# A change to a kernel

A Trainium2 kernel in raw Bass. Each change is traced through the code before it is run; then its result is given, and at the end why.

## The inputs

The reference program's inputs, by name, type and shape:

~~~text
x: float32 [3125, 256]
src: int32 [50000]
dst: int32 [50000]
edge_attr_16: float32 [50000, 16]
edge_type_3: int32 [50000]
node_type_6: int32 [3125]
L0_gnn_Wk: float32 [6, 256, 256]
L0_gnn_bk: float32 [6, 256]
L0_gnn_Wq: float32 [6, 256, 256]
L0_gnn_bq: float32 [6, 256]
L0_gnn_Wv: float32 [6, 256, 256]
L0_gnn_bv: float32 [6, 256]
L0_gnn_relation_pri: float32 [3, 8]
L0_gnn_Wa: float32 [3, 32, 32]
L0_gnn_Wm: float32 [3, 32, 32]
L0_gnn_ln_g: float32 [256]
L0_gnn_ln_b: float32 [256]
L0_mix_Wqkv: float32 [768, 256]
L0_mix_ln1_g: float32 [256]
L0_mix_ln1_b: float32 [256]
L0_mix_W1: float32 [256, 256]
L0_mix_b1: float32 [256]
L0_mix_W2: float32 [256, 256]
L0_mix_b2: float32 [256]
L0_mix_ln2_g: float32 [256]
L0_mix_ln2_b: float32 [256]
L0_ffn_attention_mask: float32 [8, 1, 1, 128]
L0_ffn_wr: float32 [256, 1]
L0_ffn_br: float32 [1]
L0_ffn_w1: float32 [256, 1024]
L0_ffn_b1: float32 [1024]
L0_ffn_w2: float32 [1024, 256]
L0_ffn_b2: float32 [256]
~~~

## The kernel

This version passes the check below. Parts that the changes do not touch are left out, as marked.

~~~python
from contextlib import ExitStack
import numpy as np
import concourse.bass as bass
import concourse.mybir as mybir
F32 = mybir.dt.float32
I32 = mybir.dt.int32
BF16 = mybir.dt.bfloat16
ALU = mybir.AluOpType
ACT = mybir.ActivationFunctionType
AX = mybir.AxisListType.X
ds = bass.ds
P = 128
N, D = 3125, 256
C = D // P
H, DK = 8, 32
NTY, ETY = 6, 3
# ... lines 17 to 22 left out
EG = 4
BT = 2 * EG
NB = -(-E // (P * BT))
ET = NB * BT
NG = ET // EG
NHG = 2 * NG
RING = 7
RING_BIG = RING - 1
QRING = 4
WN = 21
KW = WN * ETY
# ... lines 34 to 56 left out
def build(nc, a, out):
# ... lines 58 to 67 left out
    with ExitStack() as ctx:
# ... lines 69 to 75 left out
            def take(self, *shape):
                n = int(np.prod(shape))
                v = self.t[:, self.at:self.at + n]
                self.at += n
                assert self.at <= self.size, self.at
                if len(shape) == 2:
                    return v.rearrange("p (a b) -> p a b", b=shape[1])
                if len(shape) == 3:
                    return v.rearrange("p (a b c) -> p a b c", b=shape[1], c=shape[2])
                if len(shape) == 4:
                    return v.rearrange("p (a b c d) -> p a b c d", b=shape[1], c=shape[2], d=shape[3])
                return v
        ident = sb("ident", [P, P])
# ... lines 89 to 120 left out
        big = Arena("big", NG * C * 2 * KW + RING_BIG * EG * 2 * D)
        edge = Arena("edge", 7808)
# ... lines 123 to 145 left out
        slot_i = big.take(NS).bitcast(I32)
        slot_j = big.take(NS)
        typ_i = big.take(P).bitcast(I32)
        typ_t = big.take(P)
        is_ty = big.take(NTY, NT)
        before_ty = big.take(NTY, NT)
        total_ty = big.take(NTY, NT)
        scan = [big.take(NTY, NT) for _ in range(2)]
        tiles_i = big.take(NTY).bitcast(I32)
        tiles_f = big.take(NTY)
        start_f = big.take(NTY + 1)
        pos_f = big.take(NT)
        tile_i, lane_i = big.take(NT).bitcast(I32), big.take(NT).bitcast(I32)
        tile_f, lane_f = big.take(NT), big.take(NT)
        pad_f, slot_f, empty_f = (big.take(NS) for _ in range(3))
        stats = big.take(NT, 6)
        mv_all = big.take(NT, 2)
        var_all = big.take(NT)
        rstd_all = big.take(NT)
        slot_ty = big.take(NS)
        slot_tyi = big.take(NS).bitcast(I32)
        from_i = big.take(NS).bitcast(I32)
        to_i = big.take(NS).bitcast(I32)
        xs_at = big.at
        xs = big.take(2, D)
        xT_s = big.take(2, D)
        kmin = big.take(2, D)
        kexp = big.take(2, D)
        kf = big.take(2, D)
        state = edge.take(C, D + 1)
        stateT = edge.take(C, C * P)
        nmr_all = edge.take(NT)
        xg = edge.take(2, D)
        xgT = edge.take(2, D)
        wq = edge.take(2, C * D)
        qT = edge.take(2, C * P)
        mix_end = big.at
        big.reset(mix_at)
        qmin = big.take(2, D)
        qexp = big.take(2, D)
        qf = big.take(2, D)
        tx = big.take(2, D)
        xh = big.take(2, D)
        x1T = big.take(3, D)
        hT = big.take(2, D)
        assert big.at <= rel_end
        big.reset(xs_at)
        x2m = big.take(2, D)
        mo = big.take(2, D)
        den = big.take(2, H)
        sts, mvs, rss = big.take(4, 6), big.take(4, 2), big.take(4, 2)
        nmr = big.take(2)
        x1g = big.take(3, D)
        assert big.at <= mix_end
        tab_at = edge.at
        lane_of = edge.take(NT, P // 2).rearrange("p a b -> p (a b)").bitcast(BF16).rearrange("p (t m) -> p t m", m=P)
        slot_of_node = edge.take(NT, NS).rearrange("p a b -> p (a b)").bitcast(BF16).rearrange("p (t m) -> p t m", m=2 * NS)
        in_tile = edge.take(NT, NS)
        edge.reset(tab_at)
        tab_kv = edge.take(2, 2 * D)
        tab_q = edge.take(2, ETY * D)
        xr = edge.take(2, D)
        edge.reset()
        big.reset()
        ustore = big.take(NG, C, 2 * KW)
        kv_at = big.at
        kv = big.take(RING_BIG, EG, 2 * D)
        kv_slots = [kv[:, s, :, :] for s in range(RING_BIG)] + [wmix[:, :].rearrange("p (k d) -> p k d", k=EG)]
        ohT = edge.take(2, 2 * P)
        dist = edge.take(2 * P)
        oneh = edge.take(RING, 2, P)
        qwin = edge.take(QRING, D)
# ... lines 218 to 224 stand in the diff
        edge.reset()
        big.reset()
        fb_s = big.take(ET, H)
        fb_s3 = big.take(ET, TH)
        fb_qi = big.take(ET).bitcast(I32)
        fb_idx = big.take(BT).bitcast(I32)
        fb_idq = big.take(BT).bitcast(I32)
        big.reset(kv_at + 2 * EG * 2 * D)
        fb_q = big.take(BT, D)
        fb_f = big.take(ET)
        fb_in = big.take(ET)
        big.reset(kv_at + 4 * EG * 2 * D)
        fb_w = big.take(ET, H)
        fb_acc = big.take(C, KW + 1)
        fb_iota = big.take(KW + 1)
        fb_off = big.take(1)
        fb_m = big.take(TH)
        fb_mT = big.take(1)
        big.reset(kv_at)
        fb_v = big.take(BT, D)
        fb_oh = big.take(BT, KW + 1)
        rows_c = edge.take(NT, D)
        selT = edge.take(C, ETY, P)
        sel96 = edge.take(TH)
        mneg = edge.take(1)
        fexp = edge.take(NB)
        fz = edge.take(NB)
        ftot = edge.take(2)
        fac = edge.take(NB)
        base_p = edge.take(2, 2)
        slot_p, in_p, tail_f = (edge.take(2) for _ in range(3))
        tail_i = edge.take(2).bitcast(I32)
        node_f, last_f, cnt_f, is_head, no_row = (edge.take(NT) for _ in range(5))
        node_i3, last_i, cnt_i = (edge.take(NT).bitcast(I32) for _ in range(3))
        edge.reset()
        big.reset(kv_at)
        fw1 = big.take(C, F)
        fw2 = big.take(FJ, D)
        stg = [big.take(C, ETY, UN * RW) for _ in range(2)]
        keep = big.take(2, UN // CG, D)
        fsp = big.take(C, ETY, NG)
        same_h, same_t = big.take(2, NHG), big.take(2, NHG)
        junk = big.take(NHG)
        step_f = big.take(NHG)
        zrow = big.take(D)
        base_f = dstf[:, 0:NHG + 1]
        heads, tails, total = wqT, w1T, w2T
        big.reset()
        cols_c = big.take(C, NP)
        ga, xn = big.take(GR, D), big.take(GR, D)
        gb = big.take(3, D)
        x3 = big.take(XR, D)
        xo2 = big.take(D)
        fh = big.take(2, FJ, GT * P)
        sm3, mv3, rs3 = big.take(3, 6), big.take(3, 2), big.take(3, 2)
        sm4, mv4, rs4 = big.take(3, 6), big.take(3, 2), big.take(3, 2)
        tri3 = big.take(P)
        limit, room = big.take(1), big.take(1)
        digits_i, cand_i, bits_i = (big.take(15).bitcast(I32) for _ in range(3))
        flip_i, top_i, digit_i, theta_i = (big.take(1).bitcast(I32) for _ in range(4))
        reach = big.take(15, NT)
        counts, enough = big.take(15), big.take(15)
        marks = big.take(2, NT)
        ahead = big.take(NT)
        run = [big.take(NT) for _ in range(2)]
        assert big.at <= kv_at
        psum = ctx.enter_context(nc.psum_tensor("ps", [P, 8 * 512], F32))
        ps = [psum[:, i * 512:(i + 1) * 512] for i in range(8)]
        hslot = [psum[:, i * 1024:(i + 1) * 1024] for i in range(2)]
        stage_sems, stage_no, settled = [], [0], [None]
        def sem(name):
            stage_sems.append(nc.alloc_semaphore(name=f"s{stage_no[0]}_{name}"))
            return stage_sems[-1]
# ... lines 298 to 318 left out
        def seen(eng, event, tile, unit=1):
            if tile is not None and isinstance(event, list):
                eng.wait_ge(event[tile.k], unit * (tile.i + 1))
            elif tile is not None:
# ... lines 323 to 341 left out
        def at_least(eng, event, count):
            if count > 0:
                eng.wait_ge(event, count)
# ... lines 345 to 389 left out
        with nc.Block() as block:
            @block.sync
            def _(sp):
# ... lines 393 to 444 left out
                def load_x(t):
                    if t is None:
# ... lines 447 to 470 left out
            def _(pool):
# ... lines 472 to 479 left out
                c(pool.memset(ident[:, :], 0.0))
                c(pool.affine_select(out=ident[:, :], in_=ident[:, :], compare_op=ALU.not_equal, fill=1.0, base=0,
# ... lines 482 to 490 left out
                pool.tensor_copy(identb[:, :], ident[:, :])
# ... lines 492 to 532 left out
                def load(t):
                    if t is None:
# ... lines 535 to 541 left out
                def store_kv(t):
                    if t is None:
# ... lines 544 to 546 left out
                def store_q(t):
                    if t is None:
# ... lines 549 to 552 left out
                def roots(t, ready, done, n):
                    if t is None:
# ... lines 555 to 559 left out
                def gained(t):
                    if t is None:
# ... lines 562 to 581 left out
            def _(act):
# ... lines 583 to 594 left out
                def front(t):
# ... lines 596 to 598 left out
                    act.activation(cols[:, :, t * P:(t + 1) * P], chunks(ps[t % 2][:, 0:D]), ACT.Copy).then_inc(cols_done, 1)
                front(0)
                for t in range(NT):
                    front(t + 1)
                    act.wait_ge(k_ps, t + 1)
                    at_least(act, exp_done, t - 1)
                    act.activation(kmin[:, t % 2, :], ps[2 + t % 2][:, 0:D], ACT.Relu, scale=-1.0).then_inc(min_done, 1)
                    at_least(act, kf_done, t - 1)
# ... lines 607 to 613 left out
                for ch in range(C):
                    ins = act.activation(state[:, ch, :], ps[5 + ch][:, 0:D + 1], ACT.Copy)
                ins.then_inc(s_state, 1)
                def turn_in(t):
                    if t is None:
# ... lines 619 to 621 left out
                    act.activation(xgT[:, t.k, :], ps[0][:, 0:D], ACT.Copy).then_inc(g_Tc, 1)
                def weights(t):
                    if t is None:
# ... lines 625 to 628 left out
                    act.activation(wq[:, t.k, :].rearrange("p (c o) -> p c o", c=C),
                                   wall[:, ds(ty, 1), :, 2 * D:3 * D].rearrange("p a c o -> p (a c) o"), ACT.Copy
                                   ).then_inc(g_w, 1)
                def q_out(t):
                    if t is None:
# ... lines 634 to 636 left out
                    for ch in range(C):
                        ins = act.activation(tab_q[:, t.k, :].rearrange("p (t c n) -> p t c n", c=C, n=P)[:, :, ch, :],
                                             ps[3 + ch][:, 0:ETY * P].rearrange("p (t n) -> p t n", t=ETY),
                                             ACT.Copy)
# ... lines 641 to 645 left out
                act.activation(stateT.rearrange("p c k -> p (c k)"), ps[4][:, :], ACT.Copy).then_inc(s_state, 1)
                turn_in(Tile(0, 0, NS))
                act.wait_ge(s_vec, 16 * N_VEC)
                def centre(t):
                    if t is None:
# ... lines 651 to 656 left out
                def elu(t):
                    if t is None:
# ... lines 659 to 665 left out
                def affine(t):
                    if t is None:
# ... lines 668 to 674 left out
                def gelu(t):
                    if t is None:
# ... lines 677 to 693 left out
            def _(pe):
                pe.wait_ge(s_const, 1)
                pe.wait_ge(s_tyf, 1)
                pe.transpose(ps[7][:, 0:NT], typ_t[0:NT, :], ident[0:NT, 0:NT]).then_inc(s_tyT, 1)
# ... lines 698 to 701 left out
                def front(t):
# ... lines 703 to 705 left out
                    at_least(pe, cols_done, t - 1)
                    for ch in range(C):
                        ins = pe.transpose(ps[t % 2][:, ch * P:(ch + 1) * P], rows[:, t, ch * P:(ch + 1) * P], ident[:, :])
# ... lines 709 to 718 left out
                def turn_edges(j, turn):
                    pe.wait_ge(s_rawf, 1)
                    at_least(pe, s_edge, turn)
                    for b in range(ERAW):
                        r = min(P, ET - b * P)
                        ins = pe.transpose(ps[7][:, b * P:b * P + r], rawf[0:r, j, b * P:(b + 1) * P], ident[0:r, 0:r])
# ... lines 725 to 727 left out
                for t in range(NT):
# ... lines 729 to 731 left out
                    at_least(pe, kf_done, t - 1)
# ... lines 733 to 759 left out
                def turn_in(t):
                    if t is None:
# ... lines 762 to 764 left out
                    for ch in range(C):
                        ins = pe.transpose(ps[0][:, ch * P:(ch + 1) * P], xg[:, t.k, ch * P:(ch + 1) * P], ident[:, :])
                    ins.then_inc(g_T, 1)
                def by_type(t):
                    if t is None:
# ... lines 770 to 778 left out
                def keys_values(t):
                    if t is None:
# ... lines 781 to 790 left out
                def queries(t):
                    if t is None:
# ... lines 793 to 800 left out
                for xc in range(C):
                    for ch in range(C):
                        ins = pe.transpose(ps[4][:, (xc * C + ch) * P:(xc * C + ch + 1) * P], state[:, ch, xc * P:(xc + 1) * P],
                                           ident[:, :])
# ... lines 805 to 815 left out
                def mix_q(t):
                    if t is None:
# ... lines 818 to 824 left out
                def mix_t(t):
                    if t is None:
# ... lines 827 to 835 left out
                def mix_h(t):
                    if t is None:
# ... lines 838 to 847 left out
                def mix_turn(t):
                    if t is None:
# ... lines 850 to 853 left out
                    for ch in range(C):
                        ins = pe.transpose(ps[6][:, ch * P:(ch + 1) * P], xh[:, t.k, ch * P:(ch + 1) * P], ident[:, :])
                    ins.then_inc(m_T, 1)
                def mix_y(t):
                    if t is None:
# ... lines 859 to 880 left out
            def _(dve):
# ... lines 882 to 1003 left out
                for t in range(NT):
                    at_least(dve, acc_done, t - 1)
# ... lines 1006 to 1059 left out
                def kv_out(t):
                    if t is None:
# ... lines 1062 to 1069 left out
                def q_bias_in(t, ty):
                    if t is None:
                        return
                    seen(dve, g_qp, t.at(-2))
                    seen(dve, g_q, t)
                    settle(dve)
                    dve.tensor_tensor(qT[:, t.k, :].rearrange("p (o n) -> p o n", n=P),
                                      ps[0][:, 0:C * P].rearrange("p (o n) -> p o n", n=P),
                                      q_bias[:, ds(ty, 1), :].rearrange("p a (o n) -> p (a o) n", n=1)
                                      .to_broadcast([P, C, P]), ALU.add).then_inc(g_qc, 1)
                dve.wait_ge(s_w, 64)
                cm = Chain(dve, vmx)
                def shift(t):
                    if t is None:
                        return
                    seen(dve, m_r1, t)
                    seen(dve, m_xh, t.at(-2))
                    dve.scalar_tensor_tensor(nmr[:, t.k:t.k + 1], mvs[:, t.k, 0:1], -1.0, rss[:, t.k, 0:1], ALU.mult, ALU.mult
                                             ).then_inc(m_rs, 1)
                def elu(t):
                    if t is None:
                        return
                    seen(dve, m_t, t.at(-2))
                    seen(dve, m_exp, t)
                    dve.scalar_tensor_tensor(qf[:, t.k, :], ps[2][:, 0:D], 0.0, qexp[:, t.k, :], ALU.max, ALU.add
                                             ).then_inc(m_kf, 1)
                def attend(t):
                    if t is None:
                        return
                    t3d = ps[5][:, 0:C * 132].rearrange("p (c m) -> p c m", c=C)
                    seen(dve, m_t, t)
                    seen(dve, m_xh, t.at(-2))
                    cm(dve.tensor_scalar(den[:, t.k, :].rearrange("p (c h) -> p c h", c=C), t3d[:, :, P:P + 4], EPS_ATTN, None,
                                         ALU.add))
                    cm(dve.reciprocal(den[:, t.k, :], den[:, t.k, :]))
                    cm(dve.tensor_tensor(tx[:, t.k, :].rearrange("p (c h d) -> p c h d", c=C, d=DK),
                                         t3d[:, :, 0:P].rearrange("p c (h d) -> p c h d", d=DK),
                                         den[:, t.k, :].rearrange("p (c h d) -> p c h d", c=C, d=1).to_broadcast([P, C, 4, DK]),
                                         ALU.mult))
                    cm(dve.tensor_tensor(tx[:, t.k, :], tx[:, t.k, :], rows[:, t.t, :], ALU.add))
                    cm(dve.bn_stats(sts[:, t.k, :], tx[:, t.k, :]))
                    dve.bn_aggr(mvs[:, t.k, :], sts[:, t.k, :]).then_inc(m_tx, 1)
                def residual(t):
                    if t is None:
                        return
                    seen(dve, m_y, t)
                    seen(dve, m_out, t.at(-2))
                    seen(dve, m_xg, t)
                    cm(dve.tensor_tensor(x2m[:, t.k, :], ps[6][:, 0:D], x1g[:, t.t % 3, :], ALU.add))
                    cm(dve.tensor_tensor(x2m[:, t.k, :], x2m[:, t.k, :], vecs["L0_mix_b2"][:, :], ALU.add))
                    cm(dve.bn_stats(sts[:, 2 + t.k, :], x2m[:, t.k, :]))
                    dve.bn_aggr(mvs[:, 2 + t.k, :], sts[:, 2 + t.k, :]).then_inc(m_c, 1)
                def finish(t):
                    if t is None:
                        return
                    seen(dve, m_c, t)
                    cm(dve.scalar_tensor_tensor(x2m[:, t.k, :], x2m[:, t.k, :], mvs[:, 2 + t.k, 0:1], vecs["L0_mix_ln2_g"][:, :],
                                                ALU.subtract, ALU.mult))
                    seen(dve, m_xin, t, 16)
                    cm(dve.tensor_tensor(xr[:, t.k, :], xr[:, t.k, :], vecs["L0_mix_ln2_b"][:, :], ALU.add))
                    seen(dve, m_r2, t)
                    seen(dve, m_st, t.at(-2), 16)
                    dve.scalar_tensor_tensor(mo[:, t.k, :], x2m[:, t.k, :], rss[:, 2 + t.k, 0:1], xr[:, t.k, :],
                                             ALU.mult, ALU.add).then_inc(m_out, 1)
                for s in range(NS + 1):
                    t, m = Tile(s // 2, s % 2, NS), Tile(s // 2, s % 2, NT)
                    residual(m.at(-5))
                    ty = kv_out(t.at(0))
                    elu(m.at(0))
                    q_bias_in(t.at(0), ty)
                    attend(m.at(-1))
                    finish(m.at(-5))
                    shift(m.at(-1))
# ... lines 1143 to 1151 stand in the diff
                "totals", "weights"))
            s_ed, s_zk = sem("edge_consts"), sem("totals_kept")
            vd, pd = sem("edge_step"), sem("edge_pool_step")
            fb_a, fb_b, fb_c, fb_d, fb_e, fb_f1, fb_g = (sem(n) for n in (
                "fb_index", "fb_rows", "fb_scores", "fb_v_kept", "fb_maxima", "fb_spread", "fb_totals"))
            fb_h, fb_i, fb_j, fb_k, fb_l, fb_v1, fb_v2, fb_v3 = (sem(n) for n in (
                "fb_v_in", "fb_messages", "fb_sums", "fb_added", "fb_row_index", "fb_step", "fb_step_2", "fb_step_3"))
            fb_n, fb_o, fb_p, fb_f2 = sem("fb_exps"), sem("fb_sum_all"), sem("fb_start"), sem("fb_window_step")
            keys_ps = ps[0][:, 0:2 * P]
            mT_ps = ps[1][0:TH, 0:P]
            mB_ps = ps[1][:, P:P + TH]
            z_ps = ps[1][0:4 * TH, 160:160 + NB]
# ... lines 1164 to 1172 stand in the diff
            def in_range(g):
                return 0 <= g < NG
            def passes_of(eng):
                return eng.value_load(npass_i[0:1, 0:1], min_val=1, max_val=NPASS)
            @block.sync
            def _(sp):
                def q_window(g):
                    s, u = g % QRING, g // QRING
                    at_least(sp, qd, g - QRING + 1)
                    for hg in range(2):
                        at = sp.value_load(base_q[0:1, 2 * g + hg:2 * g + hg + 1], min_val=0, max_val=ETY * (NP - KW // ETY - 1))
                        sp.dma_start(qwin[64 * hg:64 * hg + 64, s, :], q_rows[ds(at, 64), :]).then_inc(qin[s], 16)
                sp.wait_ge(s_end, 2)
                q_window(0)
                q_window(1)
                for g in range(2, NG):
                    q_window(g)
                n = passes_of(sp)
                with sp.If(n > 1):
                    sp.wait_ge(fb_d, 16 * (NB + 1))
                    sp.wait_ge(fb_p, 1)
                    with sp.Fori(0, NPASS) as r:
                        for hg in range(2):
                            with sp.Fori(0, NB) as b:
                                sp.wait_ge(fb_k, (2 * r + hg) * NB + b + 1)
                                settle(sp)
                                sp.dma_start(fb_v.rearrange("p k d -> p (k d)"),
                                             v_d[ds(b, 1), :, :].rearrange("b p d -> p (b d)")).then_inc(fb_h, 16)
            @block.gpsimd
            def _(pool):
                def rows_of(g):
                    s = g % RING
                    at_least(pool, yd, g - RING + 1)
                    for k in range(EG):
                        e = EG * g + k
                        pool.indirect_dma_start(kv_slots[s][:, k, :], None, kv_d[0:N, :],
                                                bass.IndirectOffsetOnAxis(ap=src_i[:, e:e + 1], axis=0)).then_inc(got[s], 16)
                pool.wait_ge(s_end, 2)
                rows_of(0)
                rows_of(1)
                pool.iota(iota_mi, pattern=[[1, 64]], base=0, channel_multiplier=0).then_inc(s_ni, 1)
                for g in range(2, NG):
                    rows_of(g)
                c = Chain(pool, pd)
                c(pool.memset(selT, 0.0))
                for ch in range(C):
                    v = selT[:, ch, :, :].rearrange("p t (g d) -> p t g d", d=DK)
                    c(pool.affine_select(out=v, in_=v, compare_op=ALU.not_equal, fill=1.0, base=-4 * ch,
                                         pattern=[[-H, ETY], [-1, 4], [0, DK]], channel_multiplier=1))
                c(pool.memset(sel96, 0.0))
                for q in range(4):
                    c(pool.affine_select(out=sel96, in_=sel96, compare_op=ALU.not_equal, fill=1.0, base=-TH * q,
                                         pattern=[[-1, TH]], channel_multiplier=1))
                n = passes_of(pool)
                with pool.If(n > 1):
                    pool.wait_ge(fb_a, 1)
                    pool.iota(base_i[:, :], pattern=[[WN, NHG]], base=0, channel_multiplier=0)
                    pool.iota(fb_acc.bitcast(I32).rearrange("p a b -> p (a b)")[:, 0:KW + 1], pattern=[[1, KW + 1]], base=0,
                              channel_multiplier=0).then_inc(fb_v3, 1)
                    with pool.Fori(0, NB) as b:
                        pool.wait_ge(fb_c, b + 1)
                        pool.wait_ge(fb_d, 16 * (b + 1))
                        settle(pool)
                        pool.tensor_copy(fb_idx, src_i[:, ds(b * BT, BT)]).then_inc(fb_l, 1)
                        pool.tensor_copy(fb_idq, fb_qi[:, ds(b * BT, BT)]).then_inc(fb_l, 1)
                        pool.wait_ge(fb_l, 2 * b + 2)
                        settle(pool)
                        for k in range(BT):
                            pool.indirect_dma_start(kv[:, k // EG, k % EG, :], None, kv_d[0:N, :],
                                                    bass.IndirectOffsetOnAxis(ap=fb_idx[:, k:k + 1], axis=0)
                                                    ).then_inc(fb_b, 16)
                            pool.indirect_dma_start(fb_q[:, k, :], None, q_rows[0:N * ETY, :],
                                                    bass.IndirectOffsetOnAxis(ap=fb_idq[:, k:k + 1], axis=0)
                                                    ).then_inc(fb_b, 16)
            @block.scalar
            def _(act):
                def distances(g):
                    if not in_range(g):
                        return
                    act.wait_ge(bc, g + 1)
                    act.activation(dist, keys_ps, ACT.Abs, bias=iota_n[:, :]).then_inc(ab, 1)
                    at_least(act, qd, g - 1)
                    act.wait_ge(ab, g + 1)
                    act.activation(ohT[:, g % 2, :], dist, ACT.Relu, bias=ones[:, 0:1], scale=-1.0).then_inc(oh, 1)
                def onehots(g):
                    if not in_range(g):
                        return
                    if g == 0:
                        act.wait_ge(s_im, 1)
                        act.wait_ge(s_nk, 1)
                    at_least(act, oc, g)
                    for hg in range(2):
                        for k in range(2):
                            e = EG * g + 2 * hg + k
                            ins = act.activation(gap[:, 2 * k + hg, :], iota_m, ACT.Abs, bias=neg_key[:, e:e + 1])
                    ins.then_inc(gp, 1)
                    at_least(act, yd, g - RING + 1)
                    act.wait_ge(gp, g + 1)
                    act.activation(oneh[:, g % RING, :, :].rearrange("p k m -> p (k m)"), gap.rearrange("p a m -> p (a m)"),
                                   ACT.Relu, bias=ones[:, 0:1], scale=-1.0).then_inc(oc, 1)
                def exponentials(b):
                    if not in_range(2 * b):
                        return
                    act.wait_ge(sbt, b + 1)
# ... lines 1277 to 1323 stand in the diff
                act.activation(zsb[0:4 * TH, :], z_ps, ACT.Copy).then_inc(s_zk, 1)
                n = passes_of(act)
                with act.If(n > 1):
                    act.wait_ge(s_zk, 1)
                    act.sem_inc(fb_d, 16)
                    with act.Fori(0, NB) as b:
                        act.wait_ge(fb_b, 16 * 2 * BT * (b + 1))
                        settle(act)
                        act.dma_start(v_d[ds(b, 1), :, :].rearrange("b p (k d) -> p (b k) d", d=D),
                                      kv[:, 0:2, :, :].rearrange("p s k d -> p (s k) d")[:, :, D:2 * D]).then_inc(fb_d, 16)
                    act.wait_ge(fb_f1, 2)
                    act.activation(fb_s3, fb_s3, ACT.Exp).then_inc(fb_n, 1)
            @block.tensor
            def _(pe):
                def spread_keys(g):
                    if not in_range(g):
                        return
                    at_least(pe, oh, g)
                    for k in range(2):
                        for hg in range(2):
                            e = EG * g + 2 * hg + k
                            ins = pe.matmul(keys_ps[64 * hg:64 * hg + 64, k * P:(k + 1) * P],
                                            keyb[:, e:e + 1].to_broadcast([P, 64]), identb[:, :], start=True, stop=True)
                    ins.then_inc(bc, 1)
                def target_rows(g):
                    if not in_range(g):
                        return
                    s = g % QRING
                    pe.wait_ge(oh, g + 1)
                    pe.wait_ge(qin[s], 32 * (g // QRING + 1))
                    at_least(pe, pr, g - 1)
                    for k in range(2):
                        for hg in range(2):
                            ins = pe.matmul(qr_ps[g % 2][:, (2 * hg + k) * D:(2 * hg + k + 1) * D],
                                            ohT[64 * hg:64 * hg + 64, g % 2, k * P:(k + 1) * P],
                                            qwin[64 * hg:64 * hg + 64, s, :], start=True, stop=True)
                    ins.then_inc(qd, 1)
                def window_sums(g):
                    if not in_range(g):
                        return
# ... lines 1364 to 1385 stand in the diff
                    pe.wait_ge(exd, b + 1)
                    for u in range(2):
                        ins = pe.matmul(z_ps[:, b:b + 1], ex[:, b % 2, u * 4 * TH:(u + 1) * 4 * TH], ones[:, 0:1],
                                        start=(u == 0), stop=(u == 1))
                    ins.then_inc(zz, 1)
                def turn_maxima(b):
                    if not in_range(2 * b):
                        return
                    pe.wait_ge(mxd, b + 1)
                    at_least(pe, mr, b)
                    pe.transpose(ps[1][:, 0:P], mx[:, b % 2, :], ident[:, :]).then_inc(mT, 1)
                def spread_maxima(b):
                    if not in_range(2 * b):
                        return
                    pe.wait_ge(mr, b + 1)
                    at_least(pe, sbt, b)
                    pe.matmul(mB_ps, mall[0:TH, b:b + 1].to_broadcast([TH, P]), ident[0:TH, 0:TH],
                              start=True, stop=True).then_inc(mB, 1)
                pe.wait_ge(s_end, 2)
                pe.wait_ge(s_ed, 1)
# ... lines 1406 to 1440 stand in the diff
                    pe.transpose(ps[1][:, 0:P], mx[:, 0, :], ident[:, :]).then_inc(fb_e, 1)
                    pe.wait_ge(fb_e, 3)
                    pe.matmul(mB_ps, fb_mT[0:TH, :].to_broadcast([TH, P]), ident[0:TH, 0:TH],
                              start=True, stop=True).then_inc(fb_f1, 1)
                    pe.wait_ge(fb_g, 1)
                    pe.matmul(ps[1][0:TH, 160:161], fb_m, ones[:, 0:1], start=True, stop=True).then_inc(fb_o, 1)
                    pe.wait_ge(fb_p, 1)
                    with pe.Fori(0, NPASS) as r:
                        for hg in range(2):
                            with pe.Fori(0, NB) as b:
                                pe.wait_ge(fb_i, (2 * r + hg) * NB + b + 1)
                                for ch in range(C):
                                    for k in range(BT):
                                        ins = pe.matmul(sum_ps[:, ch * 64:ch * 64 + 64], fb_v[:, k, ch * P:(ch + 1) * P],
                                                        fb_oh[:, k, :], start=(k == 0), stop=(k == BT - 1))
                                ins.then_inc(fb_j, 1)
            @block.vector
            def _(dve):
                c = Chain(dve, vd)
                def products(g):
                    if not in_range(g):
                        return
                    u = g % RING
                    dve.wait_ge(got[u], 64 * (g // RING + 1))
                    dve.wait_ge(qd, g + 1)
                    k_rows = kv_slots[u][:, :, 0:D]
                    dve.tensor_tensor(k_rows, k_rows, qr_ps[g % 2].rearrange("p (k d) -> p k d", d=D), ALU.mult
                                      ).then_inc(pr, 1)
                def head_sums(g):
                    if not in_range(g):
                        return
                    dve.wait_ge(pr, g + 1)
                    dve.tensor_reduce(scr[:, g // 2 % 2, (g % 2) * EG * H:(g % 2 + 1) * EG * H].rearrange("p (k h) -> p k h", h=H),
                                      kv_slots[g % RING][:, :, 0:D].rearrange("p k (h d) -> p k h d", d=DK), AX, ALU.add
                                      ).then_inc(sc, 1)
                def tiles_by_type(b):
                    return s3[:, b % 2, 0:BT * TH].rearrange("p (k j) -> p k j", j=TH)
                def mark(b):
                    if not in_range(2 * b):
                        return
                    dve.wait_ge(sc, 2 * b + 2)
                    at_least(dve, exd, b - 1)
                    dve.tensor_tensor(s3[:, b % 2, 0:BT * TH].rearrange("p (k t h) -> p k t h", t=ETY, h=H),
                                      scr[:, b % 2, :].rearrange("p (k t h) -> p k t h", t=1, h=H).to_broadcast([P, BT, ETY, H]),
                                      mask3[:, BT * b:BT * (b + 1), :].rearrange("p k (t h) -> p k t h", h=1)
                                      .to_broadcast([P, BT, ETY, H]), ALU.add).then_inc(mk, 1)
                def maxima(b):
                    if not in_range(2 * b):
                        return
                    dve.wait_ge(mk, b + 1)
                    at_least(dve, mT, b - 1)
                    dve.tensor_reduce(mx[:, b % 2, 0:TH], s3[:, b % 2, :].rearrange("p (k j) -> p j k", j=TH), AX, ALU.max
                                      ).then_inc(mxd, 1)
                def maximum(b):
                    if not in_range(2 * b):
                        return
                    dve.wait_ge(mT, b + 1)
                    dve.tensor_reduce(mall[0:TH, b:b + 1], mT_ps, AX, ALU.max).then_inc(mr, 1)
                def subtract(b):
                    if not in_range(2 * b):
                        return
                    dve.wait_ge(mB, b + 1)
                    v = tiles_by_type(b)
                    dve.tensor_tensor(v, v, mB_ps.rearrange("p (k j) -> p k j", k=1).to_broadcast([P, BT, TH]), ALU.subtract
                                      ).then_inc(sbt, 1)
                def weights(b):
                    if not in_range(2 * b):
                        return
                    dve.wait_ge(exd, b + 1)
                    dve.tensor_reduce(wgt[:, b % 2, :].rearrange("p (k h) -> p k h", h=H),
                                      ex[:, b % 2, :].rearrange("p (k t h) -> p k h t", t=ETY, h=H), AX, ALU.add
                                      ).then_inc(ws, 1)
                def messages(g):
                    if not in_range(g):
                        return
                    dve.wait_ge(ws, g // 2 + 1)
                    v = kv_slots[g % RING][:, :, D:2 * D].rearrange("p k (h d) -> p k h d", d=DK)
                    dve.tensor_tensor(v, v, wgt[:, g // 2 % 2, (g % 2) * EG * H:(g % 2 + 1) * EG * H]
                                      .rearrange("p (k h d) -> p k h d", h=H, d=1).to_broadcast([P, EG, H, DK]), ALU.mult
                                      ).then_inc(ms, 1)
# ... lines 1521 to 1559 left out
                dve.wait_ge(ue, NG)
                n = passes_of(dve)
                with dve.If(n > 1):
# ... lines 1563 to 1598 left out
                    dve.tensor_copy(fb_iota, fb_acc.bitcast(I32).rearrange("p a b -> p (a b)")[:, 0:KW + 1])
# ... lines 1600 to 1604 left out
                    with dve.Fori(0, NPASS) as r:
                        for hg in range(2):
                            cw.turn(2 * r + hg, 9)
# ... lines 1608 to 1612 left out
                            with dve.Fori(0, NB) as b:
                                i = (2 * r + hg) * NB + b
                                dve.wait_ge(fb_h, 16 * (i + 1))
                                settle(dve)
                                dve.tensor_tensor(fb_oh, fb_iota.rearrange("p (k m) -> p k m", k=1).to_broadcast([P, BT, KW + 1]),
                                                  keyb[:, ds(b * BT, BT)].rearrange("p (k m) -> p k m", m=1)
                                                  .to_broadcast([P, BT, KW + 1]), ALU.is_equal)
# ... lines 1620 to 1625 left out
                                dve.tensor_tensor(fb_acc, fb_acc, sum_ps[:, 0:C * 64].rearrange("p (c m) -> p c m", c=C),
                                                  ALU.add).then_inc(fb_k, 1)
                            dve.wait_ge(fb_k, (2 * r + hg + 1) * NB + 1)
                            settle(dve)
                            cw(dve.tensor_copy(
                                ustore[:, ds(r, 1), :, hg * KW:(hg + 1) * KW].rearrange("p a c k -> p (a c) k"),
                                fb_acc[:, :, 0:KW]))
# ... lines 1633 to 1640 left out
        sc_first, sc_second, ck_ps, ck_kept = (sem(n) for n in (
            "scaled_first", "scaled_second", "rows_ps", "rows_kept"))
# ... lines 1643 to 1679 left out
        with nc.Block() as block:
            @block.sync
            def _(sp):
# ... lines 1683 to 1708 left out
                def load_xn(t):
                    at_least(sp, ad, t - GR + 1)
# ... lines 1711 to 1727 left out
            def _(pool):
# ... lines 1729 to 1756 left out
                def gather(t):
                    if t >= NT:
                        return
                    at_least(pool, g1, t - GR + 1)
# ... lines 1761 to 1784 left out
            def _(act):
                act.wait_ge(s_mneg, 1)
                act.activation(fexp[0:TH, :], mall[0:TH, :], ACT.Exp, bias=mneg[0:TH, :]).then_inc(s_fexp, 1)
                for ch in range(C):
                    act.wait_ge(s_fsp, ch + 1)
                    act.activation(fsp[:, ch, :, :].rearrange("p t (b u) -> p (t b) u", u=2),
                                   ps[1 + ch][:, 0:ETY * NB].rearrange("p (a u) -> p a u", u=1).to_broadcast([P, ETY * NB, 2]),
                                   ACT.Copy).then_inc(s_fspc, 1)
                for ck in range(NCK):
                    k, n = ck // (UN // CG), chunk_groups(ck) * RW
                    act.wait_ge(ck_ps, ck + 1)
                    at_least(act, ck_st[k % 2], 16 * (k // 2))
                    act.activation(keep[0:n, k % 2, ck % (UN // CG), :], ps[4 + ck % 4][0:n, 0:D], ACT.Copy).then_inc(ck_kept, 1)
                act.wait_ge(s_total[0], 1)
                act.activation(total[0:HW, 0, :], ps[0][0:HW, 0:D], ACT.Copy).then_inc(s_totalk[0], 1)
                def put(t):
                    act.wait_ge(x3_T, t + 1)
                    act.activation(cols[:, :, t * P:(t + 1) * P], chunks(ps[6 + t % 2][:, 0:D]), ACT.Copy).then_inc(x3_Tc, 1)
# ... lines 1803 to 1806 left out
                def gelu(p, q):
                    w = len(period(p)) * P
                    at_least(act, y_in, min(NT, GT * (p - 1)))
# ... lines 1810 to 1825 left out
            def _(pe):
# ... lines 1827 to 1839 left out
                for ck in range(NCK):
                    k, n, at = ck // (UN // CG), chunk_groups(ck) * RW, ck % (UN // CG) * CR
                    at_least(pe, ck_kept, ck - 3)
# ... lines 1843 to 1859 left out
                def turn(t):
                    pe.wait_ge(x3d, t + 1)
                    at_least(pe, x3_Tc, t - 1)
                    for ch in range(C):
                        ins = pe.transpose(ps[6 + t % 2][:, ch * P:(ch + 1) * P], x3[:, t % XR, ch * P:(ch + 1) * P], ident[:, :])
# ... lines 1865 to 1869 left out
                def up(p, q):
                    w = len(period(p)) * P
                    pe.wait_ge(x3_Tc, min(NT, GT * (p + 1)))
                    at_least(pe, hd, p * NQ + q - 1)
# ... lines 1874 to 1879 left out
                def down(t):
                    p = t // GT
                    pe.wait_ge(hd, (p + 1) * NQ)
                    at_least(pe, y_ok, t - 1)
# ... lines 1884 to 1911 left out
            def _(dve):
# ... lines 1913 to 1966 left out
                for k in range(NU):
                    at_least(dve, ck_ps, chunks_through(k - 2) if k > 1 else 0)
# ... lines 1969 to 1996 left out
                def gnn_var(i):
                    dve.wait_ge(st3, i + 1)
                    at_least(dve, r3, 2 * (i - 2))
                    dve.bn_aggr(mv3[:, i % 3, :], sm3[:, i % 3, :]).then_inc(v3, 1)
                def gained(i):
                    dve.wait_ge(v3, i + 1)
                    at_least(dve, rwd, i - 2)
# ... lines 2004 to 2013 left out
                def ffn_var(i):
                    dve.wait_ge(st4, i + 1)
                    at_least(dve, r4, 2 * (i - 2))
                    dve.bn_aggr(mv4[:, i % 3, :], sm4[:, i % 3, :]).then_inc(v4, 1)
                def normed(i):
                    dve.wait_ge(r4, 2 * i + 2)
                    dve.wait_ge(v4, i + 1)
                    at_least(dve, x3_T, i - XR + 1)
                    at_least(dve, gt, i - XR + 1)
# ... lines 2023 to 2027 left out
                def gate(i):
                    at_least(dve, gt, i)
# ... lines 2030 to 2164 left out
~~~

## The check

Each version is built for the chip and then run in the instruction-level simulator with its race detector on. The run must end, and the outputs must be finite and agree with the reference within bounds. A version can fail by a data race, a semaphore race, a deadlock, NaN or inf, wrong values, a read of memory that it has not written, or a refusal by the build. The simulator fills memory that was never written with NaN and refuses most reads of bytes that still belong to an earlier tile.

## Change 1, to the kernel above

~~~diff
--- before.py
+++ after.py
@@ -218,7 +218,6 @@
         s3 = edge.take(2, (BT + 1) * TH)
         ex = edge.take(2, BT * TH)
         mx = edge.take(2, P)
-        ysum = edge.take(D)
         neg_key = edge.take(ET)
         iota_m, iota_mi = edge.take(64), edge.take(64).bitcast(I32)
         gap = edge.take(4, 64)
@@ -1143,9 +1142,9 @@
             settled[0] = sem("settled_edges")
             got = [sem(f"rows_in{k}") for k in range(RING)]
             qin = [sem(f"q_window_in{k}") for k in range(QRING)]
-            bc, ab, oh, oc, qd, pr, sc, ms, yd, ye, ud, ue = (sem(n) for n in (
+            bc, ab, oh, oc, qd, pr, sc, ms, yd, ue = (sem(n) for n in (
                 "keys_spread", "distances", "onehotT", "onehot", "q_rows", "products", "scores", "messages",
-                "rows_summed", "rows_kept", "sums_ps", "sums_kept"))
+                "rows_summed", "sums_kept"))
             gp, s_ni, s_im, s_nk = sem("gaps"), sem("slots_counted"), sem("slots_numbered"), sem("keys_negated")
             mk, mxd, mT, mr, mB, sbt, exd, zz, ws = (sem(n) for n in (
                 "marked", "maxima", "maxima_turned", "maxima_known", "maxima_spread", "subtracted", "exponentials",
@@ -1164,9 +1163,7 @@
             sum_ps = ps[2][:, 0:2 * P]
             late_ps = ps[4][:, 0:2 * P]
             def sums_of(g):
-                return late_ps if g in (NG - 3, NG - 1) else sum_ps
-            def rows_of_sums(g):
-                return dist if g in (NG - 3, NG - 1) else ysum
+                return (late_ps if g in (NG - 3, NG - 1) else sum_ps).rearrange("p (c g k) -> p c g k", c=C, g=2)
             scr = ps[3][:, 0:2 * BT * H].rearrange("p (u k) -> p u k", u=2)
             wgt = ps[3][:, 2 * BT * H:4 * BT * H].rearrange("p (u k) -> p u k", u=2)
             qr_ps = [psum[:, (4 + 2 * u) * 512:(6 + 2 * u) * 512] for u in range(2)]
@@ -1277,47 +1274,31 @@
                     at_least(act, zz, b - 1)
                     at_least(act, ws, b - 1)
                     act.activation(ex[:, b % 2, :], s3[:, b % 2, 0:BT * TH], ACT.Exp).then_inc(exd, 1)
-                def keep_rows(g):
-                    if not in_range(g):
-                        return
-                    act.wait_ge(yd, g + 1)
-                    if rows_of_sums(g) is dist:
-                        act.wait_ge(oh, NG)
-                        act.wait_ge(ud, g - 1)
-                    act.activation(rows_of_sums(g), sums_of(g), ACT.Copy).then_inc(ye, 1)
                 def keep_sums(g):
                     if not in_range(g):
                         return
-                    act.wait_ge(ud, g + 1)
+                    act.wait_ge(yd, g + 1)
                     act.activation(ustore[:, g, :, :].rearrange("p c (g k) -> p c g k", g=2),
-                                   sums_of(g).rearrange("p (c g k) -> p c g k", c=C, g=2)[:, :, :, 0:KW], ACT.Copy
+                                   sums_of(g)[:, :, :, 0:KW], ACT.Copy
                                    ).then_inc(ue, 1)
                 act.wait_ge(s_end, 2)
                 distances(0)
                 for b in range(-1, NB - 1):
-                    keep_sums(2 * b - 4)
                     if b >= 0:
                         distances(2 * b + 2)
-                    keep_rows(2 * b - 3)
+                    keep_sums(2 * b - 3)
                     exponentials(b - 1)
                     onehots(2 * b)
-                    keep_sums(2 * b - 3)
                     distances(2 * b + 3)
-                    keep_rows(2 * b - 2)
+                    keep_sums(2 * b - 2)
                     onehots(2 * b + 1)
-                keep_sums(NG - 6)
-                keep_rows(NG - 5)
+                keep_sums(NG - 5)
                 exponentials(NB - 2)
                 onehots(NG - 2)
-                keep_sums(NG - 5)
                 onehots(NG - 1)
-                keep_rows(NG - 4)
                 exponentials(NB - 1)
                 keep_sums(NG - 4)
-                keep_rows(NG - 3)
-                keep_rows(NG - 2)
                 keep_sums(NG - 3)
-                keep_rows(NG - 1)
                 keep_sums(NG - 2)
                 keep_sums(NG - 1)
                 act.wait_ge(zz, NB)
@@ -1364,22 +1345,16 @@
                     pe.wait_ge(ms, g + 1)
                     pe.wait_ge(oc, g + 1)
                     at_least(pe, ue, g if g < NG - 3 else g - 1)
-                    if sums_of(g) is late_ps:
+                    if g in (NG - 3, NG - 1):
                         pe.wait_ge(pr, NG)
                     s = g % RING
-                    for k in range(2):
+                    for ch in range(C):
                         for hg in range(2):
-                            ins = pe.matmul(sums_of(g)[64 * hg:64 * hg + 64, :], oneh[:, s, k, hg * 64:hg * 64 + 64],
-                                            kv_slots[s][:, 2 * hg + k, D:2 * D], start=(k == 0), stop=(k == 1))
+                            for k in range(2):
+                                ins = pe.matmul(sums_of(g)[:, ch, hg, :],
+                                                kv_slots[s][:, 2 * hg + k, D + ch * P:D + (ch + 1) * P],
+                                                oneh[:, s, k, hg * 64:hg * 64 + 64], start=(k == 0), stop=(k == 1))
                     ins.then_inc(yd, 1)
-                def turn_sums(g):
-                    if not in_range(g):
-                        return
-                    pe.wait_ge(ye, g + 1)
-                    for ch in range(C):
-                        ins = pe.transpose(sums_of(g)[:, ch * P:(ch + 1) * P], rows_of_sums(g)[:, ch * P:(ch + 1) * P],
-                                           ident[:, :])
-                    ins.then_inc(ud, 1)
                 def totals(b):
                     if not in_range(2 * b):
                         return
@@ -1406,35 +1381,27 @@
                 spread_keys(0)
                 for b in range(-1, NB - 1):
                     target_rows(2 * b + 1)
-                    turn_sums(2 * b - 4)
                     turn_maxima(b - 1)
                     if b >= 0:
                         spread_keys(2 * b + 2)
                     window_sums(2 * b - 3)
                     spread_maxima(b - 1)
-                    turn_sums(2 * b - 3)
                     totals(b - 1)
                     spread_keys(2 * b + 3)
                     target_rows(2 * b + 2)
                     window_sums(2 * b - 2)
                 target_rows(NG - 1)
-                turn_sums(NG - 6)
                 turn_maxima(NB - 2)
                 window_sums(NG - 5)
                 spread_maxima(NB - 2)
-                turn_sums(NG - 5)
                 totals(NB - 2)
                 turn_maxima(NB - 1)
                 window_sums(NG - 4)
                 spread_maxima(NB - 1)
-                turn_sums(NG - 4)
                 window_sums(NG - 3)
+                totals(NB - 1)
                 window_sums(NG - 2)
-                turn_sums(NG - 3)
-                totals(NB - 1)
                 window_sums(NG - 1)
-                turn_sums(NG - 2)
-                turn_sums(NG - 1)
                 n = passes_of(pe)
                 with pe.If(n > 1):
                     pe.wait_ge(fb_e, 1)
~~~

### Trace

1. The hunks, in order.
 - Arena: `ysum` (D = 256 floats) leaves `edge`; `neg_key`, `iota_m`, `iota_mi` and `gap` slide down by 256 floats.
 - Semaphores: `ye` and `ud` go; `yd` and `ue` stay.
 - `sums_of(g)` now returns ps[2] or ps[4], columns 0:256, viewed as p,c,g,k; `rows_of_sums` goes.
 - ACT: `keep_rows` goes; `keep_sums` waits on `yd` and takes the places of `keep_rows`.
 - PE `window_sums`: operands swapped, eight matmuls of 64 columns; `turn_sums` goes.
 - PE schedule: the `turn_sums` calls go, and `totals(NB-1)` moves ahead of `window_sums(NG-2)`.

2. Arena shift. NT = 25 (3125 nodes, 128 lanes) and TH = 24. In `edge`: ohT 0:512, dist to 768, oneh to 2560, qwin to 3584, s3 (2·9·24) to 4016, ex to 4400, mx to 4656. `neg_key` started at 4912 and now starts at 4656. Who used 4656:4912 before? In the mixing phase: state 514, stateT 1026, nmr_all 1051, xg 1563, xgT 2075, wq 3099, qT 3611, tab_kv 4635, tab_q to 6171. Both the old and the new start lie in `tab_q`, so the moved buffers meet the same earlier user at their start. Its readers must finish before the edge stage. Pool writes `iota_mi` only after `pool.wait_ge(s_end, 2)`. The writer of `neg_key` is in left-out lines.

3. Later user of the same arena: Pool's `selT` is written during this block. rows_c takes 25·256 = 6400, so selT is 6400:7168. The moved buffers have gone downwards, away from it. No new overlap arises, and with one buffer fewer space only shrinks.

4. Orientation of the new matmul. A matmul gives lhsT.T @ rhs. Now lhsT = `kv_slots[s][:, 2 * hg + k, D + ch * P:D + (ch + 1) * P]`, [128 edges, 128 dims]; rhs = `oneh[:, s, k, hg * 64:hg * 64 + 64]`, [128 edges, 64 slots]. The output is [128 dims, 64 slots] into `sums_of(g)[:, ch, hg, :]`, columns ch·128 + hg·64. The old path made rows [hg·64 + slot, 256 dims] and transposed chunk ch to columns ch·128 + (hg·64 + slot), partition = dim. That is the same place and value. The largest column is 1·128 + 64 + 63 = 255, within one bank. Both operands are fp32 in SBUF (slot 6 uses wmix, which the old matmul read too), with K = 128, M = 128, N = 64 and a PSUM destination: legal. Index 2·hg + k matches the edge tile e = EG·g + 2·hg + k used by `onehots`, whose gap index 2k + hg becomes (k, hg·64 + m) in `oneh`.

5. Do the four groups in one bank destroy each other? The Trainium skill's PSUM page says that a start clears the has_written bits of the whole bank over the written quadrants, but not the data. The order is ch, hg, then k innermost: (0,0,k0),(0,0,k1),(0,1,k0),(0,1,k1) and so on. Each group's k = 1 directly follows its own k = 0 in program order, so the bit it needs is set. A later group's start clears only bits of groups that are already complete. With k outermost this would have broken; as written, the sums hold.

6. Reuse of the banks. For g < NG-3, `at_least(pe, ue, g ...)`: g = 0 has no wait; g = 1 needs ue 1, ACT having read sum 0 from ps[2]. A middle g = 10 needs ue 10. At g = NG-3 (ps[4]) ue >= NG-4: group NG-4 may still sit in ps[2], another bank. At g = NG-2 (ps[2]) ue >= NG-3: group NG-4 is kept. At g = NG-1 (ps[4]) ue >= NG-2: NG-3 is kept. `keep_sums` increments `ue` strictly in g order, so the counts name the right groups.

7. ps[4] belongs also to qr_ps[0], which DVE reads in `products`. `if g in (NG - 3, NG - 1): pe.wait_ge(pr, NG)` requires every product to be complete. The earlier PE writes to it are from the same queue, whose matmuls complete in program order. ACT no longer writes `dist` as a staging buffer, so the removed `act.wait_ge(oh, NG)` guarded only an access that is gone.

8. Waits removed with `keep_rows` and `turn_sums`: did another buffer rely on them? kv slots: Pool waits `yd >= g - RING + 1`, and `yd` is on the last matmul that reads the slot. oneh: ACT waits on the same count. PSUM read by `keep_sums`: `act.wait_ge(yd, g + 1)` with `yd` on the last of eight matmuls. ustore columns: KW = 63 of each 64, all written. dist: Abs then Relu with `ab`; the next Abs follows the next `bc`, which itself follows `oh`. keys_ps is guarded by `oh`. None leaned on `ye` or `ud`.

9. Deadlock in the loop, iteration b. ACT: distances(2b+2), keep_sums(2b-3), exponentials(b-1), onehots(2b), distances(2b+3), keep_sums(2b-2), onehots(2b+1). PE: target_rows(2b+1), turn_maxima(b-1), spread_keys(2b+2), window_sums(2b-3), spread_maxima(b-1), totals(b-1), spread_keys(2b+3), target_rows(2b+2), window_sums(2b-2). For b = -1 the negative groups return at once. At b = 1, window_sums(-1) is skipped; window_sums(0) needs ms 1, hence exd 1 from exponentials(0), which stands earlier on ACT, then keep_sums(0) follows. At b = 2, window_sums(1) needs ue 1 from keep_sums(0), which ACT reached in the previous trip. keep_sums(1) needs yd 2, which PE issues before spread_maxima(1); exponentials(1) then needs sbt 2. No cycle. Each keep_sums wait on `yd` stands where keep_rows had the same wait.

10. The tail. The loop ends with keep_sums and window_sums at NG-6. Next window_sums(NG-5) needs ue NG-5, given by keep_sums(NG-6). exponentials(NB-2) follows; window_sums(NG-4) needs exd NB-1 and ue NG-4, given; spread_maxima(NB-1); window_sums(NG-3) needs oc NG-2 and ue NG-4. Does the moved `totals(NB-1)` block? It needs exd NB, that is exponentials(NB-1), which needs sbt NB from spread_maxima(NB-1), already issued. onehots(NG-1) before it needs only yd NG-7. Then keep_sums(NG-4) frees window_sums(NG-2), keep_sums(NG-3) frees window_sums(NG-1), and ACT closes with NG-2 and NG-1. All NG groups are counted, so `dve.wait_ge(ue, NG)` is met. DVE's own order (1521 to 1559) is left out; its needs on PE and ACT that are printed are met at the same points.

11. ps[1] collisions from the moved totals. It writes z_ps in ps[1], which DVE reads through mT_ps and mB_ps. exd NB follows sbt NB, the completion of subtract(NB-1), the last printed DVE read there before the fallback. In the loop, turn_maxima(b) follows totals(b-1), which has waited past subtract(b-1). ACT reads z_ps after `zz >= NB`. That holds.

12. Names: `sum_ps` stays two-dimensional for the fallback, where `sum_ps[:, ch * 64:ch * 64 + 64]` still works. No printed line uses ye, ud, ysum or rows_of_sums any more.

13. Weighing. No fault was found. The riskiest new access is the four accumulation groups sharing one bank, closed by k being the innermost loop; next is the reuse of ps[4], closed by `pe.wait_ge(pr, NG)` and the `ue` count. What remains is the left-out DVE schedule. The forecast is that this version passes.

Verdict before the run: it passes the check (chance of passing: 93 in 100).

### Result

The version passed the check. It also gave the right result on a Trainium2 chip.

## Why change 1 passed

A near version failed with a data race:

~~~text
PsumBankConflict: PSUM bank conflict (core 0): Activation READ(ps) and the earlier PE WRITE(ps) both use PSUM bank 2, partitions 0-31, and nothing orders them: the earlier instruction is PE instruction #918 and engine Activation is only synchronized with PE instructions through #906.
Prior Instruction I-13005 :  PE Matmult out=[dt.float32@ps_set+1344:[[4096, 128], [1, 64]]] in=[dt.float32@edge_set+1088:[[7808, 128], [1, 64]], dt.float32@big_set+28024:[[36984, 128], [1, 128]]] start_tensor_calc=True stop_tensor_calc=False tile_size=(128, 128) tile_position=(0, 0) 
[cut]
~~~

From that version to this one:

~~~diff
--- before.py
+++ after.py
@@ -1162,6 +1162,7 @@
             z_ps = ps[1][0:4 * TH, 160:160 + NB]
             sum_ps = ps[2][:, 0:2 * P]
+            late_ps = ps[4][:, 0:2 * P]
             def sums_of(g):
-                return ps[2][:, g % 2 * 2 * P:(g % 2 + 1) * 2 * P].rearrange("p (c g k) -> p c g k", c=C, g=2)
+                return (late_ps if g in (NG - 3, NG - 1) else sum_ps).rearrange("p (c g k) -> p c g k", c=C, g=2)
             scr = ps[3][:, 0:2 * BT * H].rearrange("p (u k) -> p u k", u=2)
             wgt = ps[3][:, 2 * BT * H:4 * BT * H].rearrange("p (u k) -> p u k", u=2)
@@ -1284,16 +1285,15 @@
                 distances(0)
                 for b in range(-1, NB - 1):
-                    keep_sums(2 * b - 4)
                     if b >= 0:
                         distances(2 * b + 2)
+                    keep_sums(2 * b - 3)
                     exponentials(b - 1)
                     onehots(2 * b)
-                    keep_sums(2 * b - 3)
                     distances(2 * b + 3)
+                    keep_sums(2 * b - 2)
                     onehots(2 * b + 1)
-                keep_sums(NG - 6)
+                keep_sums(NG - 5)
                 exponentials(NB - 2)
                 onehots(NG - 2)
-                keep_sums(NG - 5)
                 onehots(NG - 1)
                 exponentials(NB - 1)
@@ -1345,5 +1345,7 @@
                     pe.wait_ge(ms, g + 1)
                     pe.wait_ge(oc, g + 1)
-                    at_least(pe, ue, g - 1)
+                    at_least(pe, ue, g if g < NG - 3 else g - 1)
+                    if g in (NG - 3, NG - 1):
+                        pe.wait_ge(pr, NG)
                     s = g % RING
                     for ch in range(C):
~~~

The easiest place to break is PSUM bank 2: PE fills it for one group while ACT copies out another. The rule is in the Trainium skill's PSUM page and in the message: two engines on one bank and quadrant need an order, even at different columns.

In the near version `sums_of` returned `ps[2][:, g % 2 * 2 * P:...]`, two halves of the same bank, and PE waited only for `at_least(pe, ue, g - 1)`. The message's write is at ps+1344, column 320 of bank 2: the odd half, `ch` 0, `hg` 1, with start set and stop unset. Its `oneh` offset 1088 is ring slot 1, `k` 0. ACT's read is likely `keep_sums` of the group before, in the even half; ACT was synchronized with PE only through #906, before #918.

Here `at_least(pe, ue, g if g < NG - 3 else g - 1)` makes PE wait until group g-1 is copied. The last three groups, allowed one more in flight, alternate ps[4], ps[2], ps[4], so PE and ACT are in different banks. Bank 4 is also `qr_ps[0]`; `pe.wait_ge(pr, NG)` ends DVE's reads first. With `k` innermost, each start clears bits only of finished sums.

The trace in hindsight. The forecast was right. Step 6 decided it, counting `ue` per bank; step 7 closed bank 4 and step 5 the has_written bits.
Step 1, "takes the places of `keep_rows`", is false in the tail: `keep_rows(NG - 4)` stood before `exponentials(NB - 1)`, while `keep_sums(NG - 4)` stands after it. Step 9's similar sentence holds for the loop.
Step 10, "needs only yd NG-7", is false: `onehots(NG - 1)` also waits for `oc` at NG-1 and `gp` at NG, both raised by ACT itself.
Steps 2 and 10 left the `neg_key` writer and the DVE schedule to left-out lines; the pass settles both for the simulator, and the chip run gave right values.

To carry over. When PSUM results are double-buffered so that one engine writes while another reads, check that the two buffers lie in different banks or different quadrants, or that the wait count ends the read before any write to that bank and quadrant; disjoint columns are not enough.
